# A change to a kernel

A Trainium2 kernel in raw Bass. Each change is traced through the code before it is run; then its result is given, and at the end why.

## The inputs

The reference program's inputs, by name, type and shape:

~~~text
x: float32 [32, 64, 256]
cond_1024: float32 [32, 256]
L0_cond_W: float32 [256, 512]
L0_cond_b: float32 [256]
L0_cond_alpha: float32 [256]
L0_ffn_W_A: float32 [8, 64, 256]
L0_ffn_W_B: float32 [8, 512, 64]
L0_ffn_W_up: float32 [8, 512, 256]
L0_ffn_W_down: float32 [8, 256, 512]
L1_cond_Wx: float32 [256, 256]
L1_cond_Wh: float32 [256, 256]
L1_cond_b: float32 [256]
L1_ffn_w1: float32 [1024, 256]
L1_ffn_w2: float32 [256, 1024]
~~~

## The kernel

This version passes the check below. Parts that the changes do not touch are left out, as marked.

~~~python
import numpy as np
import concourse.bass as bass
from concourse import mybir
from contextlib import ExitStack
F32 = mybir.dt.float32
F16 = mybir.dt.float16
I32 = mybir.dt.int32
ALU = mybir.AluOpType
ACT = mybir.ActivationFunctionType
AXX = mybir.AxisListType.X
P = 128
BATCH, STEPS, D = 32, 64, 256
KT = D // P
E, R, F = 8, 64, 512
FT = F // P
HID = 4 * D
HT = HID // P
NTOK = BATCH * STEPS
TILES = NTOK // P
SPT = P // BATCH
STILES = 2 * NTOK // P + E - 1
FAR = 1000
EARLY = 9
FIRST = 2 * EARLY - E + 1
CAP = NTOK // P
COLS = E * CAP
EARLY_COLS = E * EARLY
# ... lines 28 to 30 left out
def live(t, count=TILES):
    return not isinstance(t, int) or 0 <= t < count
def later(n):
    return not isinstance(n, int) or n >= 1
def adaln_ffn(nc, x_fm, x_tm, h0_fm, w0, biases, alpha, wa, wb, wup, wdn, w1c, w1, w2, out):
# ... lines 36 to 39 left out
    with ctx:
        def sb(name, shape, dt=F32):
            return ctx.enter_context(nc.sbuf_tensor(name, shape, dt))
        def sem(name):
            return ctx.enter_context(nc.semaphore(name))
        ident = sb("ident", [P, P], F16)
        ident_f = sb("ident_f", [P, P])
        ones = sb("ones", [P, P], F16)
        before = sb("before", [P, P], F16)
        onesf = sb("onesf", [P, P])
        iota_slot = sb("iota_slot", [P, P], F16)
        iota_pos = sb("iota_pos", [P, STILES], F16)
        token_id = sb("token_id", [P, TILES])
# ... lines 53 to 69 left out
        stage = [sb(f"stage{i}", [P, 4096]) for i in range(2)]
        rows = stage[1][:, :].rearrange("p (t d) -> p t d", t=TILES)
# ... lines 72 to 74 left out
        wdn_s = sb("wdn_s", [P, 2, FT, E, D], F16)
# ... lines 76 to 81 left out
        h_hi = [sb(f"h_hi{i}", [P, KT, P], F16) for i in range(2)]
# ... lines 83 to 89 stand in the diff
        score = sb("score", [P, E, TILES])
# ... lines 91 to 96 left out
        both = sb("both", [P, E, TILES], F16)
# ... lines 98 to 101 left out
        row_in = sb("row_in", [P, 2, TILES])
        col_of = sb("col_of", [P, 2, TILES])
# ... lines 104 to 119 left out
        diff = sb("diff", [P, TILES])
# ... lines 121 to 127 stand in the diff
        silu, act = (terms[:, c].rearrange("p s k b a -> p (s k b a)") for c in range(2))
        free_w = wrec[:, :, :, :].rearrange("p m k d -> p (m k d)")
# ... lines 130 to 136 stand in the diff
        peak2 = sb("peak2", [P, 4])
# ... lines 138 to 146 left out
        early = [z[:, a, 0:EARLY * P].bitcast(F16).rearrange("p (c t s) -> p c t s", c=2, t=EARLY) for a in range(2)]
# ... lines 148 to 163 stand in the diff
        hg = bank[2][:, 4 * KT * BATCH:5 * KT * BATCH].rearrange("p (k b) -> p k b", k=KT)
        used_7 = [0]
        def part_7(a, b=1):
            first = used_7[0]
            used_7[0] += a * b
            return bank[7][:, first:first + a * b]
        score_p, score2_p, rev_p, pick1_p = (part_7(E, EARLY).rearrange("p (e t) -> p e t", e=E) for _ in range(4))
        rk_p, rk2_p, first_col_p = (part_7(2, EARLY).rearrange("p (c t) -> p c t", c=2) for _ in range(3))
        load_p = part_7(E)
# ... lines 173 to 178 stand in the diff
        s_const = sem("s_const")
# ... lines 180 to 187 left out
        s_restage = [sem(f"s_restage{i}") for i in range(2)]
# ... lines 189 to 193 left out
        s_wts = sem("s_wts")
        s_prep = sem("s_prep")
        s_h0 = sem("s_h0")
        pre_ready = sem("pre_ready")
# ... lines 198 to 207 left out
        gate_mm = sem("gate_mm")
        ga_out = sem("ga_out")
        ga_st = [sem(f"ga_st{i}") for i in range(2)]
        sq_done = sem("sq_done")
# ... lines 212 to 216 left out
        sel_ready = [sem(f"sel_ready{c}") for c in range(2)]
# ... lines 218 to 223 stand in the diff
        s_diff = sem("s_diff")
# ... lines 225 to 228 left out
        position_mm = sem("position_mm")
# ... lines 230 to 237 stand in the diff
        gl_ready = sem("gl_ready")
        g_mm = sem("g_mm")
        u_mm = sem("u_mm")
        silu_r = sem("silu_r")
        act_r = sem("act_r")
# ... lines 243 to 254 left out
        x1_ready = sem("x1_ready")
        x1_hi_r = sem("x1_hi_r")
        x1_split = sem("x1_split")
        x1t_mm = sem("x1t_mm")
        x1t_ready = sem("x1t_ready")
        pre2 = sem("pre2")
        h2_ready = sem("h2_ready")
# ... lines 262 to 278 left out
        s_h0b = sem("s_h0b")
# ... lines 280 to 288 left out
        wst = [stage[0][:, c * KT * HID:(c + 1) * KT * HID] for c in range(2)]
        wq = [w1_q[:, :, :].rearrange("p k n -> p (k n)"), w2_q[:, :, :].rearrange("p k n -> p (k n)")]
        @block.sync
        def _(sp):
# ... lines 293 to 321 left out
            store_gates(TILES - 1, 1)
# ... lines 323 to 329 stand in the diff
                store_y(j, j % 4)
            def store_out(tile, par):
                sp.wait_ge(out_ready, tile + 1)
                sp.dma_start(out[bass.ds(tile * P, P), :], out_sb[par][:, :]).then_inc(out_st[par], 16)
# ... lines 334 to 336 left out
            sp.wait_ge(out_st[0], 16 * TILES // 2)
            sp.wait_ge(out_st[1], 16 * TILES // 2)
        @block.gpsimd
        def _(pool):
            own = [0]
            def then_wait(ins):
                own[0] += 1
                ins.then_inc(s_pool, 1)
                pool.wait_ge(s_pool, own[0])
            zq = TILES // 4
            def high(hi, src):
                return pool.tensor_scalar(hi, src, 1.0, 0.0, ALU.mult, ALU.add)
            def load_staged(n):
                for dst, src in staged[n]:
                    pool.dma_start(dst, src).then_inc(s_restage[n % 2], 16)
            def split_z(tile):
                cols = slice(tile * P, (tile + 1) * P)
                then_wait(high(z_hi[:, :, cols], z[:, :, cols]))
                pool.tensor_tensor(z_lo[:, :, cols], z[:, :, cols], z_hi[:, :, cols], ALU.subtract).then_inc(s_zs, 1)
            pool.memset(ident[:, :], 0.0).then_inc(s_pool, 1)
# ... lines 357 to 362 stand in the diff
                               base=0, pattern=[[-1, P]], channel_multiplier=1)
            pool.affine_select(out=ident[:, :], in_=ident[:, :], compare_op=ALU.not_equal, fill=1.0,
# ... lines 365 to 381 left out
            def split(hi, lo, src):
                then_wait(high(hi, src))
                return pool.tensor_tensor(lo, src, hi, ALU.subtract)
# ... lines 385 to 393 left out
            then_wait(split(wb_s[:, 0], wb_s[:, 1], stage[1][:, :].rearrange("p (e f) -> p e f", e=E)))
            load_staged(3)
            for k in range(KT):
                pool.wait_ge(s_restage[k], 16)
# ... lines 398 to 427 stand in the diff
                                        ).then_inc(gathered[par], 16)
                pool.indirect_dma_start(out=gs[par][:, 0:R], out_offset=None, in_=ga_dram[0:tokens * E, :],
# ... lines 430 to 438 stand in the diff
            pool.wait_ge(ga_st[0], 16 * TILES // 2)
            pool.wait_ge(ga_st[1], 16 * TILES // 2)
            def gather_y(t, par, c, tiles=STILES):
                if c == 0:
                    if live(t - 2):
                        pool.wait_ge(x1_ready, t - 1)
# ... lines 445 to 478 left out
        def _(sc):
# ... lines 480 to 487 left out
            def copy_gates(t, par):
                sc.wait_ge(gate_mm, t + 1)
                if live(t - 2):
                    sc.wait_ge(ga_st[par], 8 * (t - par))
                sc.activation(ga_s[par][:, :], bank[4 + par][:, :], ACT.Copy).then_inc(ga_out, 1)
            def copy_rows(t, par, half):
                if half == 0:
                    sc.wait_ge(rows_t, t + 1)
                    if live(t - 2):
                        sc.wait_ge(rows_st[par], 8 * (t - par))
                sc.activation(hs_out[par][:, half * D:(half + 1) * D], bank[3][:, half * P:(half + 1) * P].bitcast(F16),
                              ACT.Copy).then_inc(rows_out, 1)
            def square(t, par, half):
                if live(t - 1) and squares_of(t) is sq:
                    sc.wait_ge(score_done, 2 * t - 1 + half)
                cols = slice(half * 256, (half + 1) * 256)
                sc.activation(squares_of(t)[:, cols], bank[4 + par][:, cols], ACT.Square).then_inc(sq_done, 1)
            def gate_tile(k, par):
                for s in range(SPT):
                    n = SPT * k + s
                    cols = slice(s * BATCH, (s + 1) * BATCH)
                    sc.wait_ge(pre_ready, n + 1)
                    sc.wait_ge(hl_done, n + 1)
                    sc.activation(gate[:, :, :, 1], fm(par)[:, :, cols], ACT.Sigmoid).then_inc(gate_ready, 1)
                    if live(k - 1) and s in (1, 2):
                        copy_rows(k - 1, 1 - par, s - 1)
                    sc.wait_ge(v_ready, n + 1)
                    sc.activation(h_hi[par][:, :, cols], v[:, :, :, 1], ACT.Tanh).then_inc(hi_ready, 1)
# ... lines 516 to 523 stand in the diff
                sc.activation(terms[:, par, :, :, :, 0], z[:, :, bass.ds(t * P, P)].rearrange("p k (s b) -> p s k b", s=SPT),
# ... lines 525 to 528 left out
            sc.activation(iota_p, iota_slot[:, :], ACT.Copy).then_inc(s_table, 1)
            sc.activation(rev_p, rev_e[:, :, 0:EARLY], ACT.Copy).then_inc(s_table, 1)
# ... lines 531 to 537 left out
            with sc.Fori(2, (TILES - 2) // 2) as i:
                gate_tile(2 * i, 0)
# ... lines 540 to 548 stand in the diff
                    sc.wait_ge(y_st[b], 4 * (j - b))
# ... lines 550 to 556 left out
            def copy_in(j, par):
                sc.wait_ge(xt_mm, j + 1)
                if live(j - 2, STILES):
                    sc.wait_ge(u_mm, j - 1)
                    sc.wait_ge(g_mm, j - 1)
                sc.activation(xt[par][:, :, :, :].rearrange("p a k t -> p (a k t)"), bank[0][:, 0:D].bitcast(F16), ACT.Copy
                              ).then_inc(xt_ready, 1)
                sc.activation(gh_s[par][0:R, :], bank[0][0:R, 2 * P:3 * P], ACT.Copy).then_inc(gh_ready, 1)
            def silu_of(j, par):
                sc.wait_ge(g_mm, j + 1)
                if isinstance(j, int) and j == 0:
                    sc.wait_ge(hl_done, STEPS + 1)
                if live(j - 1, STILES):
                    sc.wait_ge(act_r, j)
# ... lines 571 to 596 stand in the diff
            with sc.Fori(3, (STILES - 3) // 4) as i:
                for q in range(1, 5):
                    expert_tile(4 * i + q, q % 4)
            def copy_x1t(t):
                sc.wait_ge(x1t_mm, t + 1)
# ... lines 602 to 626 left out
            def copy_xqt(t):
                sc.wait_ge(xqt_mm, t + 1)
                sc.activation(xqt[:, :, :], fm16(2, KT), ACT.Copy, bias=-ROUND).then_inc(xqt_ready, 1)
            def tanh_tile(k, par):
                for s in range(SPT):
                    if live(k):
                        n = SPT * k + s
# ... lines 634 to 640 stand in the diff
                        sc.activation(warm[:, 2:3], c_round[:, :], ACT.Gelu)
# ... lines 642 to 667 left out
        def _(pe):
# ... lines 669 to 708 left out
            def gates_of(t, par, first, end):
# ... lines 710 to 717 left out
                if end == 6:
                    ins.then_inc(gate_mm, 1)
            def gate_tile(k, par):
                for s in range(SPT):
                    n = SPT * k + s
                    if later(n):
                        pe.wait_ge(hi_ready, n)
                        recur(par, s, 0, lo_ready, n).then_inc(pre_ready, 1)
# ... lines 726 to 732 stand in the diff
                        z_project(k + 1, 1 - par, s - 2)
# ... lines 734 to 737 left out
                    if isinstance(k, int):
                        if (k, s) == (12, 1):
                            rank_early()
                        if (k, s) == (12, 2):
                            place_of(0, 6)
                        if (k, s) == (13, 3):
                            inverse_early(((0, 0), (0, 1), (0, 2), (0, 3)))
# ... lines 745 to 751 stand in the diff
                mm(o, before[:, :], chosen, start=True, stop=False, skip_group_check=True)
# ... lines 753 to 761 left out
            def rank_early():
                pe.wait_ge(both_ready[0], 1)
                ranks(6, 0, 0, EARLY).then_inc(rank_mm[0], 1)
            def rank_late():
                pe.wait_ge(both_ready[1], 1)
                ranks(1, 1, EARLY, TILES - EARLY).then_inc(rank_mm[1], 1)
            def place_of(c, b):
                pe.wait_ge(avail_ready[c], 1)
                mm(bank[b][:, 129:130], before[:, :], avail[:, c:c + 1], start=True, stop=True).then_inc(place_mm[c], 1)
            def inverse_early(pairs):
                pe.wait_ge(sel_ready[0], 1)
# ... lines 773 to 780 stand in the diff
                pe.wait_ge(sel_ready[1], 1)
                pe.wait_ge(hot_ready[1], n)
                for m in range(n):
                    ins = mm(bank[1][:, 256:384], late[0][:, m % 2, m // 2, :], late[1][:, m % 2, m // 2, :],
                             start=m == 0, stop=m == n - 1)
                ins.then_inc(inv_mm[1], 1)
            def list_of(c, b):
                n = (FIRST, STILES - FIRST)[c]
                pe.wait_ge(inv_ready[c], 1)
                mm(bank[b][:, 132:132 + n], col_e[:, :], sel[:, 0:n], start=True, stop=True)
                mm(bank[b][:, 196:196 + n], inv_s[:, :], sel[:, 0:n], start=True, stop=True).then_inc(list_mm[c], 1)
# ... lines 792 to 808 left out
            def experts():
                packed = pe.snap(word_reg, min_val=0, max_val=E ** 4 - 1)
                found = {}
                def expert(c):
                    if c not in found:
                        found[c] = pe.snap((packed >> 3 * (c + 1)) & (E - 1), min_val=0, max_val=E - 1)
                    return found[c]
                return expert
            parts = ((0, 0), (0, 1), (1, 0))
# ... lines 818 to 831 stand in the diff
                    pe.wait_ge(silu_r, j)
                for part in range(2):
# ... lines 834 to 836 left out
            def up(j, par, kt, e):
# ... lines 838 to 859 left out
            def down(j, e):
# ... lines 861 to 864 left out
                for n, (ft, a, b) in enumerate(todo):
                    if n == 2 * FT:
                        pe.wait_ge(at_lo_r, j + 1)
                    ins = mm(bank[6][:, 0:D], act_t[:, a, ft, :], w_slice(wdn_s, b, ft, e),
# ... lines 869 to 885 stand in the diff
                    down(j - 1, expert(c - 1))
                if live(j + 1, STILES):
                    up(j + 1, 1 - par, 0, expert(c + 1))
            transposed_in(0, 0)
            pe.wait_ge(hi_ready, STEPS)
            gates_of(TILES - 1, 1, 0, 4)
            pe.wait_ge(lo_ready, STEPS)
            gates_of(TILES - 1, 1, 4, 6)
            rows_of(TILES - 1, 1)
            pe.wait_ge(s_wts, 1)
            pe.wait_ge(s_word, 1)
            load_word(0)
# ... lines 898 to 915 stand in the diff
                if m == 6:
# ... lines 917 to 920 left out
                    mm(bank[1][:, 384:384 + COLS], position_of[:, :], ident[:, :], start=True, stop=True
                       ).then_inc(position_mm, 1)
            with pe.Fori(7, (STILES - 5) // 2) as i:
# ... lines 924 to 940 stand in the diff
            def x1_project(t, par, ft):
                if ft == 0:
# ... lines 943 to 980 left out
            def tanh_tile(k, par):
                for s in range(SPT):
                    if live(k):
                        n = SPT * k + s
                        if later(n):
                            pe.wait_ge(h2_ready, n)
# ... lines 987 to 989 left out
                    if isinstance(k, int) and (k, s) == (0, 0):
# ... lines 991 to 997 stand in the diff
# ... lines 998 to 1031 left out
        def _(dve):
            ve = nc.vector
            own = [0]
            def link(ins):
                own[0] += 1
                ins.then_inc(s_prep, 1)
                dve.wait_ge(s_prep, own[0])
# ... lines 1039 to 1041 left out
            ve.memset(c_inv127[:, :], 1.0 / 127.0)
# ... lines 1043 to 1049 stand in the diff
            link(ve.memset(leak[:, :, :], 1.0))
# ... lines 1051 to 1061 left out
            last = slice(P - BATCH, P)
# ... lines 1063 to 1084 left out
            def gate_tile(k, par):
                for s in range(SPT):
# ... lines 1087 to 1093 left out
                    if isinstance(k, int):
# ... lines 1095 to 1106 left out
                        if (k, s) in hot_after_scan:
# ... lines 1108 to 1113 stand in the diff
                    nxt = terms[:, par, s + 1] if s + 1 < SPT else terms[:, 1 - par, 0]
# ... lines 1115 to 1135 left out
            def sum_squares(t, half):
                dve.wait_ge(sq_done, 2 * t + half + 1)
                es = slice(half * E // 2, (half + 1) * E // 2)
                of = score if isinstance(t, int) and t >= EARLY else score_p
                ve.tensor_reduce(by_token(of[:, es, bass.ds(t, 1)]),
                                 squares_of(t)[:, half * 256:(half + 1) * 256].rearrange("p (a e r) -> p a e r", a=1, r=R),
                                 AXX, ALU.add).then_inc(score_done, 1)
# ... lines 1143 to 1147 left out
            def largest(c, of, n):
                src, rev = tables(c, of)
                link(ve.tensor_reduce(top[:, c, of], by_token(src), AXX, ALU.max))
                link(ve.tensor_tensor(rt_a[:, :, of], src, top[:, c:c + 1, of].broadcast_to([P, E, n]), ALU.is_equal))
            def lowest_index(c, of):
                src, rev = tables(c, of)
                link(ve.tensor_tensor(rt_b[:, :, of], rt_a[:, :, of], rev, ALU.mult))
                link(ve.tensor_reduce(best[:, c, of], by_token(rt_b[:, :, of]), AXX, ALU.max))
            def choose(c, of, n):
                src, rev = tables(c, of)
                chosen = best[:, c:c + 1, of].broadcast_to([P, E, n])
                if of is ea and c == 1:
                    ve.tensor_tensor(pick1_p[:, :, :], rev, chosen, ALU.is_equal)
                link(ve.tensor_tensor(pick[:, c, :, of], rev, chosen, ALU.is_equal))
            def without_first(of):
                to = tables(1, of)[0]
                link(ve.scalar_tensor_tensor(to, pick[:, 0, :, of], -BIG, tables(0, of)[0], ALU.mult, ALU.add))
# ... lines 1165 to 1219 left out
            def hots_late(first, end):
                for n in range(first, end):
                    c, t = n % 2, n // 2
                    of = EARLY + t
                    ve.tensor_scalar(late[0][:, c, t, :], iota_slot[:, :], col_of[:, c, of:of + 1], None, ALU.is_equal)
                    ve.tensor_scalar(late[1][:, c, t, :], iota_slot[:, :], row_in[:, c, of:of + 1],
                                     token_id[:, of:of + 1], ALU.is_equal, ALU.mult).then_inc(hot_ready[1], 1)
            def pick_late(c):
                largest(c, la, late_n)
                lowest_index(c, la)
                choose(c, la, late_n)
                if c == 0:
                    without_first(la)
# ... lines 1233 to 1289 left out
            def look_up(first, end):
                for t in range(first, end):
                    for c in range(2):
                        ins = ve.scalar_tensor_tensor(products[:, t - first, c], iota_slot[:, :], col_of[:, c, t:t + 1], position_all[:, :],
# ... lines 1294 to 1302 left out
            def root_step():
                link(ve.reciprocal(root_q[:, :, :], root[:, :, :]))
                link(ve.tensor_tensor(root_q[:, :, :], root_q[:, :, :], top[:, :, :], ALU.mult))
                link(ve.tensor_tensor(root[:, :, :], root[:, :, :], root_q[:, :, :], ALU.add))
                link(ve.tensor_scalar(root[:, :, :], root[:, :, :], 0.5, None, ALU.mult))
            def mix_difference():
                ve.tensor_tensor(diff[:, :], root[:, 0, :], root[:, 1, :], ALU.subtract).then_inc(s_diff, 1)
# ... lines 1310 to 1314 left out
            def gates_low(j, par):
                dve.wait_ge(gh_ready, j + 1)
                ve.tensor_tensor(gh_s[par][R:P, :], bank[0][0:R, 2 * P:3 * P], gh_s[par][0:R, :], ALU.subtract
                                 ).then_inc(gl_ready, 1)
            def act_low(j, par):
# ... lines 1320 to 1326 stand in the diff
                    dve.wait_ge(silu_r, j + 1)
                    dve.wait_ge(u_mm, j + 1)
# ... lines 1329 to 1381 stand in the diff
            expert_tile(13, 1)
# ... lines 1383 to 1394 left out
            for m in range(8):
                expert_tile(16 + m, m % 2)
                c, cols = m // 4, quarter[m % 4]
# ... lines 1398 to 1405 left out
            def row_of(t):
                return rows[:, bass.ds(t, 1), :].rearrange("p a d -> p (a d)")
            def combine_first(t, par):
                dve.wait_ge(c_gath[par], 16 * (t - par) + 32)
                if isinstance(t, int) and live(t - 1):
                    dve.wait_ge(x1_ready, t)
                ve.scalar_tensor_tensor(xa[:, :], ya[par][:, :], mixw[:, 0, bass.ds(t, 1)], row_of(t),
                                        ALU.mult, ALU.add).then_inc(c_xa, 1)
            def combine_second(t, par):
# ... lines 1415 to 1445 stand in the diff
                ve.tensor_reduce(peak[:, 0:1], bank[2][:, 0:D], AXX, ALU.max,
# ... lines 1447 to 1475 left out
            def tanh_tile(k, par):
                early = isinstance(k, int) and k < 2
                for s in range(SPT):
                    if live(k):
# ... lines 1480 to 1494 stand in the diff
                        if live(k - 1):
                            scale_input(k - 1, 1 - par)
                        if early:
# ... lines 1498 to 1511 stand in the diff
                            combine_second(k + 3, 1 - par)
                    if s == 3:
# ... lines 1514 to 1516 left out
                            scale_hidden(k - 2)
# ... lines 1518 to 1523 stand in the diff
                tanh_tile(2 * i, 0)
# ... lines 1525 to 1555 left out
~~~

## The check

Each version is built for the chip and then run in the instruction-level simulator with its race detector on. The run must end, and the outputs must be finite and agree with the reference within bounds. A version can fail by a data race, a semaphore race, a deadlock, NaN or inf, wrong values, a read of memory that it has not written, or a refusal by the build. The simulator fills memory that was never written with NaN and refuses most reads of bytes that still belong to an earlier tile.

## Change 1, to the kernel above

~~~diff
--- before.py
+++ after.py
@@ -83,7 +83,6 @@
         h_lo = [sb(f"h_lo{i}", [P, KT, P], F16) for i in range(2)]
         warm = sb("warm", [P, 3])
         h0 = sb("h0", [P, KT, BATCH])
-        h32 = sb("h32", [P, KT, BATCH])
         hs_out = [sb(f"hs_out{i}", [P, 2 * D], F16) for i in range(2)]
         ga_s = [sb(f"ga_s{i}", [P, E * R]) for i in range(2)]
         sq = sb("sq", [P, E * R])
@@ -121,7 +120,7 @@
         mixw = sb("mixw", [P, 2, TILES])
         idx = [sb(f"idx{i}", [P, 2], I32) for i in range(2)]
         xs = [sb(f"xs{i}", [P, 2 * D], F16) for i in range(2)]
-        gs = [sb(f"gs{i}", [P, 2 * R]) for i in range(2)]
+        gs = [sb(f"gs{i}", [P, 2 * R]) for i in range(4)]
         xt = [sb(f"xt{i}", [P, 2, KT, P], F16) for i in range(2)]
         gh_s = [sb(f"gh_s{i}", [P, P], F16) for i in range(2)]
         terms = sb("terms", [P, 2, SPT, KT, BATCH, 2])
@@ -130,7 +129,8 @@
         act_s = free_w[:, 0:F].bitcast(F16).rearrange("p (a f) -> p a f", a=2)
         act_t = free_w[:, F:2 * F].bitcast(F16).rearrange("p (a k t) -> p a k t", a=2, k=FT)
         xa = free_w[:, 2 * F:2 * F + D]
-        x1_s = free_w[:, 2 * F + D:2 * F + 2 * D].bitcast(F16).rearrange("p (a d) -> p a d", a=2)
+        x1_s = [free_w[:, 2 * F + D:2 * F + 2 * D].bitcast(F16).rearrange("p (a d) -> p a d", a=2),
+                sq[:, 0:D].bitcast(F16).rearrange("p (a d) -> p a d", a=2)]
         x1t = free_w[:, 2 * F + 2 * D:2 * F + 3 * D].bitcast(F16).rearrange("p (a k t) -> p a k t", a=2, k=KT)
         peak = sb("peak", [P, 4])
         deq1 = [sb(f"deq1{i}", [P, 1]) for i in range(2)]
@@ -148,16 +148,17 @@
         late = [free[:, a * (TILES - EARLY) * P:(a + 1) * (TILES - EARLY) * P].bitcast(F16
                      ).rearrange("p (c t s) -> p c t s", c=2, t=TILES - EARLY) for a in range(2)]
         free_hi = z_hi[:, :, :].rearrange("p k t -> p (k t)").bitcast(F32)
+        xs += [free_hi[:, c * D:(c + 1) * D].bitcast(F16) for c in range(2)]
         hid = [free_hi[:, c * HID:(c + 1) * HID] for c in range(2)]
         free_lo = z_lo[:, :, :].rearrange("p k t -> p (k t)").bitcast(F32)
         hq = free[:, 3 * n_oh + n_oh // 2:4 * n_oh].bitcast(F16)
         hqt = free[:, 2 * n_oh:2 * n_oh + n_oh // 2].bitcast(F16).rearrange("p (k t) -> p k t", k=HT)
-        last_sq = free_lo[:, 2 * D:2 * D + E * R]
+        last_sq = {TILES - 2: free_lo[:, 4 * D:4 * D + E * R], TILES - 1: free_lo[:, 2 * D:2 * D + E * R]}
         ya, yb, out_sb = ([free_lo[:, (2 * b + c) * D:(2 * b + c + 1) * D] for c in range(2)]
                           for b in (1, 2, 3))
         y_sb = [free_lo[:, c * D:(c + 1) * D] for c in (0, 1, 6, 7)]
         def squares_of(t):
-            return last_sq if isinstance(t, int) and t == TILES - 1 else sq
+            return last_sq.get(t, sq) if isinstance(t, int) else sq
         bank = [ctx.enter_context(nc.psum_tensor(f"bank{i}", [P, 512], F32)) for i in range(8)]
         gate = bank[2][:, 0:2 * KT * BATCH].rearrange("p (k b a) -> p k b a", k=KT, a=2)
         v = bank[2][:, 2 * KT * BATCH:4 * KT * BATCH].rearrange("p (k b a) -> p k b a", k=KT, a=2)
@@ -173,6 +174,9 @@
         iota_p = part_7(P)
         def fm(b, n=KT):
             return bank[b][:, 0:n * P].rearrange("p (k t) -> p k t", k=n)
+        def state(k, s):
+            b = 3 if s else 2 if isinstance(k, int) and k == 0 else 6
+            return bank[b][:, D:D + KT * BATCH].rearrange("p (k b) -> p k b", k=KT)
         def fm16(b, n):
             return bank[b][:, 0:n * P // 2].bitcast(F16).rearrange("p (k t) -> p k t", k=n)
         s_round = sem("s_round")
@@ -218,6 +222,8 @@
         hot_ready = [sem(f"hot_ready{c}") for c in range(2)]
         hot_pool = sem("hot_pool")
         s_places = sem("s_places")
+        s_quant = sem("s_quant")
+        s_x = sem("s_x")
         inv_mm = [sem(f"inv_mm{c}") for c in range(2)]
         inv_ready = [sem(f"inv_ready{c}") for c in range(2)]
         list_mm = [sem(f"list_mm{c}") for c in range(2)]
@@ -230,8 +236,8 @@
         s_slot = sem("s_slot")
         s_tanh = sem("s_tanh")
         idx_ready = sem("idx_ready")
-        gathered = [sem(f"gathered{i}") for i in range(2)]
-        gathered_g = [sem(f"gathered_g{i}") for i in range(2)]
+        gathered = [sem(f"gathered{i}") for i in range(4)]
+        gathered_g = [sem(f"gathered_g{i}") for i in range(4)]
         xt_mm = sem("xt_mm")
         xt_ready = sem("xt_ready")
         gh_ready = sem("gh_ready")
@@ -323,7 +329,23 @@
             def store_y(j, b):
                 sp.wait_ge(y_out, j + 1)
                 sp.dma_start(y_dram[bass.ds(j * P, P), :], y_sb[b][:, :]).then_inc(y_st[b], 16)
-            with sp.Fori(0, STILES // 4) as i:
+            w1_to, w2_to = (wst[c].rearrange("p (k n) -> p k n", k=n) for c, n in ((0, KT), (1, HT)))
+            w1_from, w2_from = (w.rearrange("(k p) n -> p k n", p=P) for w in (w1, w2))
+            x_from = x_tm.rearrange("(t p) d -> p t d", p=P)
+            def load_part(n):
+                if n < 2:
+                    sp.dma_start(w1_to[:, n:n + 1, :], w1_from[:, n:n + 1, :]).then_inc(s_quant, 16)
+                elif n < 4:
+                    part = slice((n - 2) * HT // 2, (n - 1) * HT // 2)
+                    sp.dma_start(w2_to[:, part, :], w2_from[:, part, :]).then_inc(s_quant, 16)
+                else:
+                    part = slice((n - 4) * TILES // 4, (n - 3) * TILES // 4)
+                    sp.dma_start(rows[:, part, :], x_from[:, part, :]).then_inc(s_x, 16)
+            sp.wait_ge(s_wts, 1)
+            for j in range(8):
+                store_y(j, j % 4)
+                load_part(j)
+            with sp.Fori(2, STILES // 4) as i:
                 for b in range(4):
                     store_y(4 * i + b, b)
             for j in range(STILES // 4 * 4, STILES):
@@ -357,6 +379,8 @@
             pool.memset(ident_f[:, :], 0.0).then_inc(s_pool, 1)
             pool.memset(before[:, :], 1.0).then_inc(s_pool, 1)
             pool.memset(ones[:, :], 1.0)
+            for x in gs[2:]:
+                pool.memset(x[:, R:2 * R], 0.0)
             own[0] = 3
             pool.wait_ge(s_pool, 3)
             pool.affine_select(out=ident_f[:, :], in_=ident_f[:, :], compare_op=ALU.not_equal, fill=1.0,
@@ -398,30 +422,32 @@
                 src = stage[k][:, 0:UPE].rearrange("p (e f) -> p e f", e=E)
                 then_wait(split(wup_s[:, 0, k], wup_s[:, 1, k], src))
                 load_staged(4 + k)
+            def hot_second(t):
+                pool.tensor_scalar(early[0][:, 1, t, 0:EARLY_COLS], iota_slot[:, 0:EARLY_COLS], col_of[:, 1, t:t + 1], None,
+                                   ALU.is_equal)
+                pool.tensor_scalar(early[1][:, 1, t, :], iota_slot[:, :], row_in[:, 1, t:t + 1], token_id[:, t:t + 1],
+                                   ALU.is_equal, ALU.mult).then_inc(hot_pool, 1)
             for k in range(2):
                 pool.wait_ge(s_restage[k], 32)
                 src = stage[k][:, :].rearrange("p (k e f) -> p k e f", k=2, e=E)
                 for t in range(2):
-                    then_wait(split(wdn_s[:, 0, 2 * k + t], wdn_s[:, 1, 2 * k + t], src[:, t]))
+                    ft = 2 * k + t
+                    then_wait(high(wdn_s[:, 0, ft], src[:, t]))
+                    if ft == FT - 1:
+                        pool.wait_ge(s_places, 1)
+                        for n in range(EARLY):
+                            hot_second(n)
+                    then_wait(pool.tensor_tensor(wdn_s[:, 1, ft], src[:, t], wdn_s[:, 0, ft], ALU.subtract))
             pool.sem_inc(s_wts, 1)
-            pool.wait_ge(s_places, 1)
-            for t in range(EARLY):
-                pool.tensor_scalar(early[0][:, 1, t, 0:EARLY_COLS], iota_slot[:, 0:EARLY_COLS], col_of[:, 1, t:t + 1], None,
-                                   ALU.is_equal)
-                pool.tensor_scalar(early[1][:, 1, t, :], iota_slot[:, :], row_in[:, 1, t:t + 1], token_id[:, t:t + 1],
-                                   ALU.is_equal, ALU.mult).then_inc(hot_pool, 1)
-            pool.dma_start(stage[0][:, 0:KT * HID].rearrange("p (k n) -> p k n", k=KT),
-                           w1.rearrange("(k p) n -> p k n", p=P)).then_inc(s_restage[0], 16)
-            pool.dma_start(stage[0][:, KT * HID:2 * KT * HID].rearrange("p (k n) -> p k n", k=HT),
-                           w2.rearrange("(k p) n -> p k n", p=P)).then_inc(s_restage[0], 16)
-            pool.dma_start(rows, x_tm.rearrange("(t p) d -> p t d", p=P)).then_inc(s_restage[1], 16)
             pool.wait_ge(s_rows, 16)
             def split_rec(m):
                 then_wait(split(wrec_hi[:, m], wrec_lo[:, m], wrec[:, m]))
             pool.wait_ge(s_route, 1)
             def gather_h(j, par, tokens=NTOK):
-                if live(j - 2, STILES):
-                    pool.wait_ge(xt_mm, j - 1)
+                if j == 2:
+                    pool.wait_ge(pre_ready, STEPS - SPT + 1)
+                if j >= 4:
+                    pool.wait_ge(xt_mm, (j - 3, j - 1)[j >= 6])
                     pool.sem_inc(waited, 1)
                 pool.indirect_dma_start(out=xs[par][:, :], out_offset=None, in_=hs_dram[0:tokens, :],
                                         in_offset=bass.IndirectOffsetOnAxis(ap=row_of_slot[:, j, 0:1], axis=0)
@@ -430,9 +456,9 @@
                                         in_offset=bass.IndirectOffsetOnAxis(ap=row_of_slot[:, j, 1:2], axis=0)
                                         ).then_inc(gathered_g[par], 16)
             for j in range(FIRST):
-                gather_h(j, j % 2, EARLY * P)
-                if j in (1, 2):
-                    split_rec(j + 1)
+                gather_h(j, j if j < 4 else j % 2, EARLY * P)
+                if j in (5, 7):
+                    split_rec((j - 1) // 2)
             pool.wait_ge(s_route, 2)
             pool.wait_ge(rows_st[0], 16 * TILES // 2)
             pool.wait_ge(rows_st[1], 16 * TILES // 2)
@@ -516,8 +542,9 @@
                     sc.activation(hg[:, :, :], v[:, :, :, 1], ACT.Tanh).then_inc(h_ready, 1)
                     if live(k - 2) and s == 0:
                         copy_gates(k - 2, par)
-                    if live(k - 2) and s >= 2:
-                        square(k - 2, par, s - 2)
+                    shift = 1 if isinstance(k, int) and k == TILES - 1 else 2
+                    if live(k - 2) and 0 <= s - shift < 2:
+                        square(k - 2, par, s - shift)
                     if live(k + 1) and s == 1:
                         copy_z(k + 1, 1 - par)
             def copy_z(t, par):
@@ -540,9 +567,6 @@
                 gate_tile(2 * i + 1, 1)
             gate_tile(TILES - 2, 0)
             gate_tile(TILES - 1, 1)
-            sc.wait_ge(gate_mm, TILES - 1)
-            square(TILES - 2, 0, 0)
-            square(TILES - 2, 0, 1)
             def store_tile(j, b):
                 sc.wait_ge(y_mm, j + 1)
                 if live(j - 4, STILES):
@@ -571,26 +595,29 @@
                 sc.activation(silu[:, :], bank[2][:, :], ACT.Silu).then_inc(silu_r, 1)
             def expert_tile(j, q):
                 par = q % 2
-                if live(j, STILES) and not (isinstance(j, int) and j == 0):
+                if live(j, STILES):
                     silu_of(j, par)
                 if live(j - 1, STILES):
                     act_high(j - 1, 1 - par)
+                if isinstance(j, int) and j == 1:
+                    copy_rows(TILES - 1, 1, 0)
+                    copy_rows(TILES - 1, 1, 1)
                 if live(j + 2, STILES):
                     copy_in(j + 2, par)
                 if live(j - 1, STILES):
                     store_tile(j - 1, (q - 1) % 4)
             copy_in(0, 0)
-            copy_gates(TILES - 2, 0)
+            sc.wait_ge(ga_out, TILES - 1)
+            square(TILES - 2, 0, 0)
+            square(TILES - 2, 0, 1)
             sc.activation(warm[:, 1:2], c_round[:, :], ACT.Silu)
             silu_of(0, 0)
             copy_in(1, 1)
-            sc.wait_ge(gate_mm, TILES)
+            sc.wait_ge(ga_out, TILES)
             square(TILES - 1, 1, 0)
             square(TILES - 1, 1, 1)
-            copy_gates(TILES - 1, 1)
-            copy_rows(TILES - 1, 1, 0)
-            copy_rows(TILES - 1, 1, 1)
-            for j in range(13):
+            copy_in(2, 0)
+            for j in range(1, 13):
                 expert_tile(j, j % 4)
             sc.wait_ge(s_diff, 1)
             sc.activation(mixw[:, 0, :], diff[:, :], ACT.Tanh, scale=0.5).then_inc(s_tanh, 1)
@@ -634,7 +661,7 @@
                         cols = slice(s * BATCH, (s + 1) * BATCH)
                         sc.wait_ge(pre2, n + 1)
                         sc.activation(h_hi[par][:, :, cols], fm(par)[:, :, cols], ACT.Tanh)
-                        sc.activation(h32[:, :, :], fm(par)[:, :, cols], ACT.Tanh).then_inc(h2_ready, 1)
+                        sc.activation(state(k, s), fm(par)[:, :, cols], ACT.Tanh).then_inc(h2_ready, 1)
                     if isinstance(k, int) and (k, s) == (0, 0):
                         store_tile(STILES - 1, (STILES - 1) % 4)
                     if isinstance(k, int) and (k, s) == (1, 3):
@@ -726,7 +753,7 @@
                     else:
                         recur(par, s, 0, None, None).then_inc(pre_ready, 1)
                     if isinstance(k, int) and (k, s) == (14, 2):
-                        inverse_early(((1, 4), (1, 5), (1, 6), (1, 7), (1, 8), (0, 7), (0, 8)))
+                        inverse_early(((0, 7), (0, 8), (1, 5), (1, 6), (1, 7), (1, 8)))
                     if isinstance(k, int) and (k, s) == (14, 3):
                         list_of(0, 6)
                     if live(k + 1) and s >= 2:
@@ -745,7 +772,7 @@
                         if (k, s) == (14, 0):
                             inverse_early(((0, 4), (0, 5), (0, 6)))
                         if (k, s) == (14, 1):
-                            inverse_early(((1, 0), (1, 1), (1, 2), (1, 3)))
+                            inverse_early(((1, 0), (1, 1), (1, 2), (1, 3), (1, 4)))
             def ranks(b, c, first, n):
                 o = bank[b][:, 0:E * n].rearrange("p (e t) -> p e t", e=E)
                 chosen = both[:, :, first:first + n]
@@ -773,8 +800,8 @@
                 for c, t in pairs:
                     pe.wait_ge((hot_ready[0], hot_pool)[c], t + 1)
                     ins = mm(bank[6][0:EARLY_COLS, 256:384], early[0][:, c, t, 0:EARLY_COLS], early[1][:, c, t, :],
-                             start=(c, t) == (0, 0), stop=(c, t) == (0, EARLY - 1))
-                if (c, t) == (0, EARLY - 1):
+                             start=(c, t) == (0, 0), stop=(c, t) == (1, EARLY - 1))
+                if (c, t) == (1, EARLY - 1):
                     ins.then_inc(inv_mm[0], 1)
             def inverse_late():
                 n = 2 * (TILES - EARLY)
@@ -818,14 +845,17 @@
             def w_slice(w, part, kt, e):
                 return w[:, part, kt, bass.ds(e, 1), :].rearrange("p a n -> p (a n)")
             def transposed_in(j, par):
-                pe.wait_ge(gathered[par], 8 * (j - par) + 16)
+                first = isinstance(j, int) and j < 4
+                b = j if first else par
+                count = 16 if first else 8 * (j - par)
+                pe.wait_ge(gathered[b], count)
                 if live(j - 1, STILES):
                     pe.wait_ge(xt_ready, j)
                     pe.wait_ge(gl_ready, j)
                 for c in range(2 * KT):
-                    nc.tensor.transpose(fm16(0, 4)[:, c, :], xs[par][:, c * P:(c + 1) * P], ident[:, :])
-                pe.wait_ge(gathered_g[par], 8 * (j - par) + 16)
-                nc.tensor.transpose(bank[0][:, 2 * P:3 * P], gs[par][:, :], ident_f[:, :]).then_inc(xt_mm, 1)
+                    nc.tensor.transpose(fm16(0, 4)[:, c, :], xs[b][:, c * P:(c + 1) * P], ident[:, :])
+                pe.wait_ge(gathered_g[b], count)
+                nc.tensor.transpose(bank[0][:, 2 * P:3 * P], gs[b][:, :], ident_f[:, :]).then_inc(xt_mm, 1)
             def gate_product(j, par, e):
                 pe.wait_ge(gl_ready, j + 1)
                 if live(j - 1, STILES):
@@ -869,17 +899,22 @@
                              start=n == 0, stop=n == len(todo) - 1)
                 ins.then_inc(y_mm, 1)
             def expert_tile(j, par, expert, c, word_of=None):
-                if live(j - 1, STILES):
+                if live(j - 1, STILES) and not (isinstance(j, int) and j == 1):
                     transposed_act(j - 1, 1 - par)
                 up(j, par, 1, expert(c))
                 if word_of is not None:
                     load_word(word_of)
-                if isinstance(j, int) and j == 0:
-                    transposed_in(1, 1)
                 if live(j + 2, STILES):
                     transposed_in(j + 2, par)
-                if isinstance(j, int) and j == 6:
-                    list_of(1, 1)
+                if isinstance(j, int):
+                    if j == 2:
+                        rank_late()
+                    if j == 3:
+                        place_of(1, 1)
+                    if j == 6:
+                        inverse_late()
+                    if j == 7:
+                        list_of(1, 1)
                 if live(j + 1, STILES):
                     gate_product(j + 1, 1 - par, expert(c + 1))
                 if live(j - 1, STILES):
@@ -898,18 +933,17 @@
             expert = experts()
             load_word(1)
             gate_product(0, 0, expert(0))
+            transposed_in(1, 1)
             up(0, 0, 0, expert(0))
-            expert_tile(0, 0, expert, 0)
+            up(0, 0, 1, expert(0))
+            transposed_act(0, 0)
+            gate_product(1, 1, expert(1))
+            transposed_in(2, 0)
+            up(1, 1, 0, expert(1))
             for m in range(8):
                 expert = experts()
                 expert_tile(2 * m + 1, 1, expert, 0)
-                if m == 0:
-                    rank_late()
-                if m == 2:
-                    inverse_late()
                 expert_tile(2 * m + 2, 0, expert, 1, None if 2 * m + 3 == FIRST - 2 else 2 * m + 3)
-                if m == 0:
-                    place_of(1, 1)
                 if 2 * m + 3 == FIRST - 2:
                     pe.wait_ge(s_word, 2)
                     load_word(2 * m + 3)
@@ -924,17 +958,17 @@
                 expert = experts()
                 expert_tile(2 * i + 3, 1, expert, 0)
                 expert_tile(2 * i + 4, 0, expert, 1, 2 * i + 5)
-            def x1_transposed(t):
+            def x1_transposed(t, par):
                 pe.wait_ge(x1_split, t + 1)
                 if live(t - 1):
                     pe.wait_ge(x1t_ready, t)
                 at = 1 if isinstance(t, int) and t == 0 else 3
                 for c in range(2 * KT):
                     ins = nc.tensor.transpose(fm16(at, 4)[:, c, :],
-                                              x1_s[:, c // KT, (c % KT) * P:(c % KT + 1) * P], ident[:, :])
+                                              x1_s[par][:, c // KT, (c % KT) * P:(c % KT + 1) * P], ident[:, :])
                 ins.then_inc(x1t_mm, 1)
             expert = experts()
-            x1_transposed(0)
+            x1_transposed(0, 0)
             expert_tile(STILES - 2, 1, expert, 0)
             expert_tile(STILES - 1, 0, expert, 1)
             transposed_act(STILES - 1, 0)
@@ -991,7 +1025,7 @@
                         down(STILES - 1, expert(1))
                     if s == 0:
                         if live(k + 1):
-                            x1_transposed(k + 1)
+                            x1_transposed(k + 1, 1 - par)
                         if live(k - 1):
                             if isinstance(k, int) and k == TILES:
                                 pe.wait_ge(lo2, STEPS)
@@ -1043,7 +1077,7 @@
             ve.memset(bias_s[:, :, :], 0.0)
             ve.memset(near[:, :], 0.0)
             ve.memset(inv_s[:, :], 0.0)
-            for x in gs:
+            for x in gs[:2]:
                 ve.memset(x[:, R:2 * R], 0.0)
             ve.memset(taken[:, :], 0.0)
             ve.memset(gate[:, :, :, 0], 0.0)
@@ -1108,6 +1142,8 @@
                             hot_early(hot_after_scan[k, s])
                         if (k, s) == (14, 3):
                             list_rows(0, 6)
+                        if k == TILES - 1 and s >= 2:
+                            sum_squares(k - 2, s - 2)
                     dve.wait_ge(h_ready, n + 1)
                     ve.tensor_tensor(h_lo[par][:, :, cols], hg[:, :, :], h_hi[par][:, :, cols],
                                      ALU.subtract).then_inc(lo_ready, 1)
@@ -1320,7 +1356,7 @@
                 dve.wait_ge(at_hi_r, j + 1)
                 ve.tensor_tensor(act_t[:, 1, :, :].rearrange("p k t -> p (k t)"), bank[(7, 3)[par]][:, :],
                                  act_t[:, 0, :, :].rearrange("p k t -> p (k t)"), ALU.subtract).then_inc(at_lo_r, 1)
-            def expert_tile(j, par, gates_low_ahead=None):
+            def expert_tile(j, par):
                 if live(j - 1, STILES):
                     act_low(j - 1, 1 - par)
                 if live(j, STILES):
@@ -1329,53 +1365,65 @@
                     if live(j - 1, STILES):
                         dve.wait_ge(at_mm, j)
                     ve.tensor_tensor(act[:, :], silu[:, :], bank[4 + par][:, :], ALU.mult).then_inc(act_r, 1)
-                if gates_low_ahead is not None:
-                    gates_low(1, 1)
                 if live(j + 2, STILES):
                     gates_low(j + 2, par)
-            sum_squares(TILES - 3, 0)
-            sum_squares(TILES - 3, 1)
+            def copy_gates(t, par):
+                dve.wait_ge(gate_mm, t + 1)
+                dve.wait_ge(ga_st[par], 8 * (t - par))
+                ve.tensor_copy(ga_s[par][:, :], bank[4 + par][:, :]).then_inc(ga_out, 1)
+            def multiply(j, par):
+                dve.wait_ge(silu_r, j + 1)
+                dve.wait_ge(u_mm, j + 1)
+                ve.tensor_tensor(act[:, :], silu[:, :], bank[4 + par][:, :], ALU.mult).then_inc(act_r, 1)
+            copy_gates(TILES - 2, 0)
             gates_low(0, 0)
             sum_squares(TILES - 2, 0)
             sum_squares(TILES - 2, 1)
-            expert_tile(0, 0, gates_low_ahead=1)
+            copy_gates(TILES - 1, 1)
+            multiply(0, 0)
+            gates_low(1, 1)
             sum_squares(TILES - 1, 0)
             sum_squares(TILES - 1, 1)
             dve.wait_ge(score_done, 2 * TILES)
-            pick_late(0)
+            largest(0, la, late_n)
+            gates_low(2, 0)
+            lowest_index(0, la)
+            choose(0, la, late_n)
+            without_first(la)
+            expert_tile(1, 1)
             pick_late(1)
             count_both(la)
             loads(1, la)
-            expert_tile(1, 1)
+            expert_tile(2, 0)
             times_rank(1)
             ranks_late()
-            expert_tile(2, 0)
-            hots_late(0, 6)
             expert_tile(3, 1)
             place_tiles(1, 1)
-            hots_late(6, 11)
+            hots_late(0, 4)
             expert_tile(4, 0)
-            hots_late(11, 2 * late_n)
+            hots_late(4, 9)
             expert_tile(5, 1)
+            hots_late(9, 2 * late_n)
+            expert_tile(6, 0)
             add_inverse_late()
-            expert_tile(6, 0)
+            expert_tile(7, 1)
             list_rows(1, 1)
             list_words(1)
-            expert_tile(7, 1)
+            expert_tile(8, 0)
             positions()
             root_start()
             root_step()
-            expert_tile(8, 0)
-            root_step()
-            root_step()
-            mix_difference()
-            link(ve.tensor_copy(h_hi[1][:, :, last], h0[:, :, :]))
-            link(ve.tensor_tensor(h_lo[1][:, :, last], h0[:, :, :], h_hi[1][:, :, last], ALU.subtract))
-            dve.sem_inc(s_h0b, 1)
-            dve.wait_ge(s_restage[0], 64)
+            dve.wait_ge(s_quant, 64)
             quarter = [slice(q * 512, (q + 1) * 512) for q in range(4)]
             for m in range(4):
                 expert_tile(9 + m, (9 + m) % 2)
+                if m < 2:
+                    root_step()
+                if m == 2:
+                    mix_difference()
+                    link(ve.tensor_copy(h_hi[1][:, :, last], h0[:, :, :]))
+                    link(ve.tensor_tensor(h_lo[1][:, :, last], h0[:, :, :], h_hi[1][:, :, last], ALU.subtract))
+                    dve.sem_inc(s_h0b, 1)
                 for q in (2 * m % 4, 2 * m % 4 + 1):
                     ve.tensor_reduce(wabs[:, m // 2, q:q + 1], wst[m // 2][:, quarter[q]], AXX, ALU.add,
                                      apply_absolute_value=True).then_inc(s_wsum, 1)
@@ -1415,31 +1463,30 @@
                 dve.wait_ge(c_xa, t + 1)
                 ve.scalar_tensor_tensor(row_of(t), yb[par][:, :], mixw[:, 1, bass.ds(t, 1)], xa[:, :],
                                         ALU.mult, ALU.add).then_inc(x1_ready, 1)
-            def x1_high(t):
-                if isinstance(t, int):
-                    dve.wait_ge(x1_ready, t + 1)
-                if live(t - 1):
-                    dve.wait_ge(x1t_mm, t)
-                ve.tensor_scalar(x1_s[:, 0, :], row_of(t), 1.0, None, ALU.mult).then_inc(x1_hi_r, 1)
-            def x1_low(t):
+            def x1_high(t, par):
+                dve.wait_ge(x1_ready, t + 1)
+                if live(t - 2):
+                    dve.wait_ge(x1t_mm, t - 1)
+                ve.tensor_scalar(x1_s[par][:, 0, :], row_of(t), 1.0, None, ALU.mult).then_inc(x1_hi_r, 1)
+            def x1_low(t, par):
                 dve.wait_ge(x1_hi_r, t + 1)
-                ve.tensor_tensor(x1_s[:, 1, :], row_of(t), x1_s[:, 0, :], ALU.subtract).then_inc(x1_split, 1)
+                ve.tensor_tensor(x1_s[par][:, 1, :], row_of(t), x1_s[par][:, 0, :], ALU.subtract).then_inc(x1_split, 1)
             for j in range(29, STILES):
                 expert_tile(j, j % 2)
                 if j == 30:
-                    dve.wait_ge(s_restage[1], 48)
+                    dve.wait_ge(s_x, 64)
                     combine_first(0, 0)
                     combine_second(0, 0)
                 if j == 31:
-                    x1_high(0)
-                    x1_low(0)
+                    x1_high(0, 0)
+                    x1_low(0, 0)
                 if j == 36:
                     combine_first(1, 1)
                     combine_second(1, 1)
                 if j == STILES - 2:
-                    x1_high(1)
+                    x1_high(1, 1)
                 if j == STILES - 1:
-                    x1_low(1)
+                    x1_low(1, 1)
             act_low(STILES - 1, 0)
             def peak_input(t):
                 dve.wait_ge(htm_mm, t + 1)
@@ -1480,15 +1527,13 @@
                         n = SPT * k + s
                         cols = slice(s * BATCH, (s + 1) * BATCH)
                         dve.wait_ge(h2_ready, n + 1)
-                        ve.tensor_tensor(h_lo[par][:, :, cols], h32[:, :, :], h_hi[par][:, :, cols],
+                        ve.tensor_tensor(h_lo[par][:, :, cols], state(k, s), h_hi[par][:, :, cols],
                                          ALU.subtract).then_inc(lo2, 1)
                     if s == 0:
                         if live(k - 3):
                             quantiser_hidden(k - 3, 1 - par)
                         if live(k - 5):
                             write_out(k - 5, 1 - par)
-                        if live(k + 2) and not early:
-                            x1_high(k + 2)
                         if live(k - 1):
                             peak_input(k - 1)
                     if s == 1:
@@ -1498,14 +1543,13 @@
                             combine_first(k + 2, par)
                             combine_second(k + 2, par)
                         if live(k + 2) and not early:
-                            x1_low(k + 2)
+                            x1_low(k + 2, par)
                         if live(k + 3) and not early:
                             combine_first(k + 3, 1 - par)
                     if s == 2:
                         if early:
-                            x1_high(k + 2)
-                        if early:
-                            x1_low(k + 2)
+                            x1_high(k + 2, par)
+                            x1_low(k + 2, par)
                         if live(k - 2):
                             peak_hidden(k - 2, par, 0)
                         if live(k + 3) and not early:
@@ -1518,6 +1562,8 @@
                         if early and k == 1:
                             combine_first(4, 0)
                             combine_second(4, 0)
+                        if live(k + 3) and not (early and k == 0):
+                            x1_high(k + 3, 1 - par)
             for k in range(8):
                 tanh_tile(k, k % 2)
             with dve.Fori(4, (TILES - 4) // 2) as i:
~~~

### Trace

1. Diff, in order.
- h32 goes; tanh state moves to `state(k, s)` in bank 2, 3 or 6, columns 256 to 319.
- gs, gathered and gathered_g grow to 4; xs gains two views of z_hi.
- x1_s gets a second buffer in sq; last_sq gains tile 14 at free_lo 1024.
- s_quant and s_x are new; SP takes over the w1, w2 and x loads from Pool.
- Pool clears gs[2:], builds hot tables inside the last wdn split, and has new gather waits.
- ScalarE: tile 13 squares shift, gate copies 14 and 15 leave, row copy 15 moves into tile 1.
- TensorE: inverse order, tile 0 unrolled, rank, place, inverse and list moved.
- VectorE: takes gate copies, late routing shifts one tile, x1 splitting is pipelined.

2. Gather slots. `gather_h(j, j if j < 4 else j % 2, ...)`: tiles 0 to 3 use slots 0 to 3, tile 4 slot 0, tile 5 slot 1, tile 6 slot 0. Tile 4 waits xt_mm 1, tile 5 waits 2, tile 6 waits 5, so the former tenant has been transposed. TensorE expects 16 for the first four, 32 for tiles 4 and 5, 48 for tile 6; slots 0 and 1 receive exactly those counts.

3. xs[2] and xs[3] cover free_hi 0 to 511, which is z_hi, k=0, tokens 0 to 1023. Can TensorE still read z_hi? `pe.wait`-side project of tile 15 runs in tile 14 at s >= 2; `pool.wait_ge(pre_ready, STEPS - SPT + 1)` is 61, step 60, the first of tile 15. The Trainium skill's TensorE page says matmuls complete in program order. gs[2:] columns R to 2R are cleared by Pool long before its gathers, so the transpose reads written bytes.

4. Loads. SP waits `s_wts, 1`, which follows Pool's last awaited split of either stage. Parts: w1 two of one row, w2 two of four, x four of four tiles. That is 64 on s_quant and 64 on s_x, as VectorE awaits. Could it deadlock? The fourth s_quant load follows store_y(3), needing y_out 4; VectorE waits after tile 8. Stores continue with Fori(2, 9), tiles 8 to 35, then 36 to 38: each once.

5. Hot tables. Pool waits s_places without holding anything VectorE needs for it. Pairs: c=0 gives 0-3, 4-6, 7-8; c=1 gives 0-4, 5-8. All 18 appear, (0,0) starts and (1,8) stops and is last in its list, so inv_mm fires.

6. wrec aliases free_w. split_rec(2) and (3) now run after gathers 5 and 7. They read floats 1024 to 2047; act_s and act_t occupy 0 to 1023. xa, x1_s and x1t are first written around tile 30, after later gathers that follow the split on Pool.

7. Squares. Tile 13 squares at s=1,2 of tile 15 need score_done 25 and 26; VectorE sums tile 13 at s=2,3, needing sq_done 27 and 28. The place of the tile 12 sums is left out. last_sq for 14 is free_lo 1024 to 1535 and yb lies there; yb is filled far later. z_lo there holds tiles 0 to 7, already projected.

8. ga_out now has two incrementing engines. ScalarE gives 1 to 14. VectorE's copy of tile 14 follows sum_squares(13), which waits squares issued after ScalarE's copy 13 on a FIFO queue. So 15 and 16 come after 14. ga_st targets are 112 each, seven stores each. ScalarE squares 14 after ga_out 15, so both do not read bank 4 together. The square now follows the gate copy: does `up(0, 0, ...)` wait sq_done or only ga_out before overwriting bank 4? Its body is left out.

9. Startup order. TensorE: gate_product(0), transposed_in(1), up(0), transposed_act(0), gate_product(1), transposed_in(2), up(1). ScalarE copies in 0, silu 0, copies in 1, squares 15, copies in 2. VectorE: gate copy 14, low 0, sums, gate copy 15, multiply 0, low 1, sums 15, low 2. transposed_act(0) needs act_r 1, which needs u_mm 1 and silu_r 1, both earlier. transposed_in(2) needs gl_ready 2, right after multiply. No cycle.

10. copy_rows(15) reads bank 3, now after silu_of(1) and act_high(0). transposed_act(1, 1) writes bank 3, by the `(7, 3)[par]` of act_low. Formerly act_r 2 implied the row copy, since it came before silu_of(1). Now act_r 2 does not. TensorE's other printed waits before it are gl_ready 3, xt_ready 3 (copy_in(2), before the copies) and silu_r 2; none follows the row copies. A wait on rows_out would close this; the body of transposed_act is left out. Open, not proved.

11. Late routing. rank_late at tile 2 needs count_both, which precedes VectorE tile 2. TensorE's earlier needs, gl_ready 4 and act_r 2, come from VectorE tile 1. place_of at tile 3 waits avail_ready[1]; no cycle whether loads or ranks_late raises it, but only the latter would keep it off the bank 1 rank reads. Those lines are left out. In the old order loads ran before TensorE could reach rank_late, which suggests avail follows the rank reads. inverse_late at 6 needs hots finished before VectorE tile 6; list_of at 7 needs the inverse added after VectorE tile 6. Both precede what TensorE must supply.

12. Tanh state. State(k,1..3) is written to bank 3 after pre2, which TensorE raises after x1_transposed issued at s=0; matmuls finish in order. State(k,0) avoids bank 3, and avoids bank 6 for k=0 while the last down runs. The writes are fp32, legal in PSUM for ScalarE; the subtraction has one PSUM input, as VectorE requires.

13. x1 pairs. Tile 4: high at k=1, s=3, slot 0; low at k=2, s=1, slot 0. Tile 5: high at k=2, s=3, slot 1, after combine_second(5). `dve.wait_ge(x1t_mm, t - 1)` frees the slot two tiles back. sq's last sum is tile 13, long past.

14. Root steps total three, and mix_difference follows tile 11, before ScalarE's wait after tile 12.

15. Weighing: no printed line yields a certain fault. The riskiest access is the row copy in bank 3 against transposed_act(1), then bank 4 and bank 1; a failure there would be a data race. Their deciding waits are unseen. Among new printed accesses, the z_hi reuse is the boldest and is closed by the pre_ready 61 wait. A pass is forecast, with moderate confidence.

Verdict before the run: it passes the check (chance of passing: 59 in 100).

### Result

The version passed the check. It also gave the right result on a Trainium2 chip.

## Why change 1 passed

A near version failed with a data race:

~~~text
PsumBankConflict: PSUM bank conflict (core 0): DVE READ(bank4) and the earlier Activation READ(bank4) both use PSUM bank 4, partitions 0-31, and nothing orders them: the earlier instruction is Activation instruction #291 and engine DVE is only synchronized with Activation instructions through #287.
Prior Instruction I-1313 : ACT Activation out=[dt.float32@z_lo_set+1280:[[2048, 128], [1, 256]]] in=[dt.float32@bank4_set+256:[[512, 128], [1, 256]], 0, 1, 0] func=ActivationFunctionType.Square  update:S[sq_done]++1
Current Instruction I-7655 : DVE TensorCopy wait:S[ga_st0]>=112 out=[dt.float32@ga_s0_set:[[512, 128], [1, 512]]] in=[dt.float32@bank4_set:[[512, 128], [1, 512]]]  update:S[ga_out]++1
~~~

From that version to this one:

~~~diff
--- before.py
+++ after.py
@@ -608,5 +608,5 @@
                     store_tile(j - 1, (q - 1) % 4)
             copy_in(0, 0)
-            sc.wait_ge(gate_mm, TILES - 1)
+            sc.wait_ge(ga_out, TILES - 1)
             square(TILES - 2, 0, 0)
             square(TILES - 2, 0, 1)
@@ -614,5 +614,5 @@
             silu_of(0, 0)
             copy_in(1, 1)
-            sc.wait_ge(gate_mm, TILES)
+            sc.wait_ge(ga_out, TILES)
             square(TILES - 1, 1, 0)
             square(TILES - 1, 1, 1)
~~~

The easiest place to break is the last gate copies, which moved from ScalarE to VectorE while ScalarE still squares the same PSUM bank. For tile 14 `copy_gates(TILES - 2, 0)` on VectorE reads all 512 columns of bank 4, and `square(TILES - 2, 0, 1)` on ScalarE reads columns 256 to 511.

In the near version ScalarE waited `sc.wait_ge(gate_mm, TILES - 1)`, which only says that the matmul is done. VectorE waits for the same matmul, so nothing orders the two readers. The message names the pair: the Activation Square I-1313, writing at z_lo +1280 (1024 + 256, the second half of tile 14), and the VectorE TensorCopy I-7655.

The rule is in the message and in the Trainium skill's PSUM page: two engines may not access one bank and quadrant at once, reads included.

Here `sc.wait_ge(ga_out, TILES - 1)` waits for 15. ScalarE's own copies, tiles 0 to 13, give 14; only VectorE's copy of tile 14 gives the fifteenth. So the squares follow that copy. `sc.wait_ge(ga_out, TILES)` does the same for tile 15 in bank 5; a conflict there under the old wait is likely, but not run.

The trace in hindsight. The forecast was right. Step 8 decided it: "ScalarE squares 14 after ga_out 15, so both do not read bank 4 together" is the order that the near version lacked. Step 15 instead ranked the bank 3 row copy as riskiest, and the z_hi reuse as boldest among the new printed accesses.

Step 10 is false in "TensorE's other printed waits before it are gl_ready 3, xt_ready 3 ... silu_r 2": `down(0)` in tile 1 also waits `at_lo_r` 1. That wait does not follow the row copies either.

The pass finds no race in the doubts about bank 3 (step 10), bank 4 before `up(0, 0, ...)` (step 8) and bank 1 (step 11); the lines that order them are left out. Steps 9 and 11 leaned on left-out bodies too, and "suggests avail follows the rank reads" was a guess.

To carry over. When one of two PSUM readers of a bank moves to another engine, check that one of the two is ordered after the other's own completion, not only after the matmul that both follow, since two engines' reads of one bank and quadrant also conflict.
